# A change to a kernel

A Trainium2 kernel in raw Bass. Each change is traced through the code before it is run; then its result is given, and at the end why.

## The inputs

From the reference program:

~~~python
kernel_name = 'mk_dlrm_tower_d1_rec_r8_d1bef4'
~~~

The reference program's inputs, by name, type and shape:

~~~text
dense_ctx: float32 [2048, 16]
ids: int32 [2048, 26]
tbl_0: float32 [1250, 32]
tbl_1: float32 [1250, 32]
tbl_2: float32 [125000, 32]
tbl_3: float32 [125000, 32]
tbl_4: float32 [1000, 32]
tbl_5: float32 [1250, 32]
tbl_6: float32 [1250, 32]
tbl_7: float32 [1000, 32]
tbl_8: float32 [1250, 32]
tbl_9: float32 [1000, 32]
tbl_10: float32 [1250, 32]
tbl_11: float32 [12500, 32]
tbl_12: float32 [1250, 32]
tbl_13: float32 [12500, 32]
tbl_14: float32 [1250, 32]
tbl_15: float32 [125000, 32]
tbl_16: float32 [1250, 32]
tbl_17: float32 [1250, 32]
tbl_18: float32 [1250, 32]
tbl_19: float32 [1000, 32]
tbl_20: float32 [125000, 32]
tbl_21: float32 [12500, 32]
tbl_22: float32 [125000, 32]
tbl_23: float32 [12500, 32]
tbl_24: float32 [1000, 32]
tbl_25: float32 [1250, 32]
W_top1: float32 [272, 512]
b_top1: float32 [512]
W_top2: float32 [512, 256]
b_top2: float32 [256]
W_top3: float32 [256, 1]
L0_rec_W1: float32 [128, 26, 26]
L0_rec_b1: float32 [128]
L0_rec_W2: float32 [128, 128, 26]
L0_rec_b2: float32 [128]
~~~

## The kernel

This version passes the check below.

~~~python
from contextlib import ExitStack
import concourse.bass as bass
from concourse import mybir
fp32 = mybir.dt.float32
int32 = mybir.dt.int32
ALU = mybir.AluOpType
ACT = mybir.ActivationFunctionType
NP = 128
B, F, K = 2048, 26, 32
H = 128
ND = 16
N1, N2 = 512, 256
TILES = B // NP
Q = NP // K
GROUPS = NP // Q
HALF = GROUPS // 2
UNIT = 4
UNITS = GROUPS // UNIT
BANK = 512
HF = F // 2
def tri(r):
    return r * (r + 1) // 2
NPAIR = tri(HF)
CONST = NPAIR
FIELD0 = 96
ROWS = FIELD0 + HF
ONE = F
TS = F + 1
PACK4 = [(0, 4), (4, 7)]
PACK2 = (7, 10)
PLAIN = (10, HF)
CROSS = [(0, 4), (4, 7), (7, 10), (10, 13)]
P4, P2, PX = 0, 4, 7
NPACK = PX + 4
V_ONE = 0
V_CROSS = 2
V_OTHER = V_CROSS + 4
V_PLAIN = V_OTHER + F
V_P4 = V_PLAIN + 2 * (HF - PLAIN[0])
V_P2 = V_P4 + 4
NV = V_P2 + 3
K4, K2, KX = 96 + tri(7), 64 + tri(10), 96 + HF
def build(nc, dense_ctx, ids, tables, W_top1, b_top1, W_top2, b_top2, W_top3, W1, b1, W2, b2, out):
    ctx = ExitStack()
    with ctx:
        def sb(name, shape, dt=fp32):
            return ctx.enter_context(nc.sbuf_tensor(name, shape, dt))
        def sem(name):
            return ctx.enter_context(nc.semaphore(name))
        idx = [sb(f"idx{n}", [NP, F], int32) for n in range(2)]
        emb = [sb(f"emb{n}", [NP, F * K]) for n in range(2)]
        embT = [sb(f"embT{n}", [NP, F * GROUPS]) for n in range(2)]
        diag = sb("diag", [NP, 2, GROUPS, Q, F + 1])
        PAIRS_SIZE, PACK_SIZE = 2 * HALF * 2 * ROWS, 2 * NPACK * NP
        work = sb("work", [NP, PAIRS_SIZE + PACK_SIZE])
        pairs = work[:, 0:PAIRS_SIZE].rearrange("p (n g c x) -> p n g c x", n=2, g=HALF, c=2)
        packs = work[:, PAIRS_SIZE:PAIRS_SIZE + PACK_SIZE].rearrange("p (n s b) -> p n s b", n=2, s=NPACK)
        t_area = sb("t_area", [NP, 2 * 2 * TS * NP])
        tsum = t_area[:, :].rearrange("p (n s b) -> p n s b", n=2, s=2 * TS)
        v = sb("v", [NP, NV, H])
        ident = sb("ident", [NP, NP])
        top1 = sb("top1", [NP, 2, N1])
        top1d = sb("top1d", [K, N1])
        top2 = sb("top2", [NP, N1 // NP, N2])
        top3 = sb("top3", [NP, N2 // NP])
        bias2 = sb("bias2", [NP, N2 // NP])
        b2k = sb("b2k", [NP, 1])
        denseT = sb("denseT", [K, B])
        z = sb("z", [NP, 2, NP])
        h1 = sb("h1", [NP, N1 // NP, NP])
        h2 = sb("h2", [NP, N2 // NP, NP])
        y = sb("y", [1, B])
        moved = work[:, 0:F * F * HF].rearrange("p (c x y z) -> p c x y z", c=2, x=HF, y=F)
        assert F * F * HF <= PAIRS_SIZE + PACK_SIZE
        cut = [0]
        def part_of_t_area(size):
            cut[0] += size
            assert cut[0] <= 2 * 2 * TS * NP
            return t_area[:, cut[0] - size:cut[0]]
        w2raw = part_of_t_area(H * F).rearrange("p (i m) -> p i m", m=F)
        w2T = part_of_t_area(F * H).rearrange("p (m h) -> p m h", h=H)
        extra = part_of_t_area(2 * F * NPAIR).rearrange("p (c y x) -> p c y x", c=2, y=F)
        w1raw = part_of_t_area(F * F).rearrange("p (r c) -> p r c", c=F)
        w1p = part_of_t_area(2 * (NPAIR + 1)).rearrange("p (c x) -> p c x", c=2)
        w1s = part_of_t_area(2 * F * HF).rearrange("p (c y z) -> p c y z", c=2, y=F)
        dense, dense_q = (v[:, s:s + TILES * K // H, :].rearrange("p s (t c) -> p (s t) c", c=K) for s in (0, 4))
        psum = ctx.enter_context(nc.psum_tensor("psum", [NP, 8, BANK], fp32))
        z_ps, h1_ps, h2_ps, y_ps = (psum[:, n, :] for n in range(4, 8))
        w1_in, w2_in, b1_in, b2_in = sem("w1_in"), sem("w2_in"), sem("b1_in"), sem("b2_in")
        dense_in, top_in = sem("dense_in"), sem("top_in")
        idx_in = [sem(f"idx_in{n}") for n in range(2)]
        gathered = [sem(f"gathered{n}") for n in range(2)]
        ident_zero, ident_ready = sem("ident_zero"), sem("ident_ready")
        dense_pad = sem("dense_pad")
        dve_own = sem("dve_own")
        sym_ready = sem("sym_ready")
        prep_full = sem("prep_full")
        prep_out = sem("prep_out")
        extra_ready = sem("extra_ready")
        consts_ready = sem("consts_ready")
        embT_ready, diag_ready = sem("embT_ready"), sem("diag_ready")
        pairs_ready = sem("pairs_ready")
        packs_ready = sem("packs_ready")
        t_full, t_out = sem("t_full"), sem("t_out")
        z_full, z_out = sem("z_full"), sem("z_out")
        h1_full, h1_out = sem("h1_full"), sem("h1_out")
        h2_full, h2_out = sem("h2_full"), sem("h2_out")
        y_full, y_out = sem("y_full"), sem("y_out")
        stored = sem("stored")
        ROWS_IN = 16 * F
        w2T_jobs = [range(m, min(m + 4, F)) for m in range(0, F, 4)]
        v_jobs = []
        for c in range(2):
            for nu in range(0, HF, 4):
                v_jobs.append([("other", c, a, V_OTHER + c * HF + a, CONST + 1, 0) for a in range(nu, min(nu + 4, HF))])
        for c in range(2):
            own = []
            for j, (lo, hi) in enumerate(PACK4):
                own += [("own", c, mu, V_P4 + mu - lo, tri(mu + 1), 32 * (2 * c + j)) for mu in range(lo, hi)]
            own += [("own", c, mu, V_P2 + mu - PACK2[0], tri(mu + 1), 64 * c) for mu in range(*PACK2)]
            own += [("own", c, mu, V_PLAIN + c * (HF - PLAIN[0]) + mu - PLAIN[0], tri(mu + 1), 0) for mu in range(*PLAIN)]
            v_jobs += [own[n:n + 4] for n in range(0, len(own), 4)]
        for j, (lo, hi) in enumerate(CROSS):
            v_jobs.append([("cross", 0, nu, V_CROSS + nu - lo, HF, 32 * j) for nu in range(lo, hi)])
        v_jobs.append([("one", c, 0, V_ONE + c, NPAIR + 1 - c, 0) for c in range(2)])
        AFTER_W2T = len(w2T_jobs)
        AFTER_MOVED = AFTER_W2T + F
        PREPS = AFTER_MOVED + len(v_jobs)
        def prep_bank(n):
            return psum[:, 4 + n % 4, :]
        block = ctx.enter_context(nc.Block())
        @block.sync
        def _(eng):
            def load_idx(t, n):
                eng.dma_start(idx[n][:, :], ids[bass.ts(t, NP), :]).then_inc(idx_in[n], 16)
            load_idx(0, 0)
            load_idx(1, 1)
            eng.dma_start(w2raw.rearrange("p i m -> p (i m)"), W2.rearrange("h i m -> h (i m)")).then_inc(w2_in, 16)
            eng.dma_start(w1raw.rearrange("p r c -> p (r c)"), W1.rearrange("h r c -> h (r c)")).then_inc(w1_in, 16)
            for c in range(2):
                eng.dma_start(w1p[:, c, NPAIR:NPAIR + 1], b1.rearrange("(h o) -> h o", o=1)).then_inc(b1_in, 16)
            eng.dma_start(b2k[:, :], b2.rearrange("(h o) -> h o", o=1)).then_inc(b2_in, 16)
            eng.wait_ge(dense_pad, 1)
            eng.dma_start(dense[:, :, 0:ND], dense_ctx.rearrange("(t p) c -> p t c", p=NP)).then_inc(dense_in, 16)
            eng.dma_start(top1[:, :, :], W_top1[0:2 * H, :].rearrange("(a p) n -> p a n", p=NP)).then_inc(top_in, 16)
            eng.dma_start(top1d[0:ND, :], W_top1[2 * H:2 * H + ND, :]).then_inc(top_in, 16)
            eng.dma_start(top1d[ND:ND + 1, :], b_top1.rearrange("(o n) -> o n", o=1)).then_inc(top_in, 16)
            eng.dma_start(top2[:, :, :], W_top2.rearrange("(a p) n -> p a n", p=NP)).then_inc(top_in, 16)
            eng.dma_start(top3[:, :], W_top3.rearrange("(p a) o -> p (a o)", p=NP)).then_inc(top_in, 16)
            eng.dma_start(bias2[:, :], b_top2.rearrange("(p a) -> p a", p=NP)).then_inc(top_in, 16)
            with eng.Fori(1, TILES // 2) as i:
                for n in range(2):
                    eng.wait_ge(gathered[n], ROWS_IN * i)
                    load_idx(2 * i + n, n)
            eng.wait_ge(y_out, TILES)
            eng.dma_start(out.rearrange("b o -> o b"), y[:, :]).then_inc(stored, 16)
            eng.wait_ge(stored, 16)
        LOADS_TOP = 6
        @block.gpsimd
        def _(eng):
            eng.memset(ident[:, :], 0.0).then_inc(ident_zero, 1)
            eng.wait_ge(ident_zero, 1)
            eng.affine_select(out=ident[:, :], in_=ident[:, :], compare_op=ALU.not_equal, fill=1.0, base=0,
                              pattern=[[-1, NP]], channel_multiplier=1).then_inc(ident_ready, 1)
            def gather(i, n):
                eng.wait_ge(idx_in[n], 16 * i + 16)
                eng.nop(nofuse=True)
                for f in range(F):
                    eng.indirect_dma_start(
                        emb[n][:, f * K:(f + 1) * K], None, tables[f],
                        bass.IndirectOffsetOnAxis(ap=idx[n][:, f:f + 1], axis=0),
                    ).then_inc(gathered[n], 16)
            gather(0, 0)
            gather(0, 1)
            with eng.Fori(1, TILES // 2) as i:
                for n in range(2):
                    eng.wait_ge(embT_ready, 2 * i + n - 1)
                    gather(i, n)
        @block.vector
        def _(eng):
            own = 0
            nc.vector.memset(dense, 1.0).then_inc(dense_pad, 1)
            nc.vector.memset(extra, 0.0)
            nc.vector.memset(diag[:, :, :, :, :], 0.0).then_inc(dve_own, 1)
            own += 1
            eng.wait_ge(dve_own, own)
            for q in range(Q):
                part = slice(K * q, K * q + K)
                nc.vector.memset(diag[part, :, :, q, ONE], 1.0)
            eng.wait_ge(w1_in, 16)
            diagonal = w1raw.rearrange("p r c -> p (r c)")[:, 0:F * F:F + 1]
            nc.vector.tensor_scalar(diagonal, diagonal, 0.5, None, ALU.mult).then_inc(dve_own, 1)
            own += 1
            eng.wait_ge(dve_own, own)
            w1t = w1raw.rearrange("p r c -> p c r")
            for c in range(2):
                mine = slice(HF * c, HF * c + HF)
                for o in range(2):
                    rows = slice(HF * (c ^ o), HF * (c ^ o) + HF)
                    nc.vector.tensor_tensor(w1s[:, c, HF * o:HF * o + HF, :], w1raw[:, rows, mine],
                                            w1t[:, rows, mine], ALU.add)
                for r in range(HF):
                    rows, cols = HF * c + r, slice(HF * c, HF * c + r + 1)
                    last = nc.vector.tensor_tensor(w1p[:, c, tri(r):tri(r) + r + 1], w1raw[:, rows, cols],
                                                   w1t[:, rows, cols], ALU.add)
            last.then_inc(sym_ready, 1)
            eng.wait_ge(dense_in, 16)
            nc.vector.transpose(dense_q.rearrange("p t c -> p (t c)"), dense.rearrange("p t c -> p (t c)"))\
                .then_inc(dve_own, 1)
            own += 1
            eng.wait_ge(dve_own, own)
            for q in range(Q):
                dst = denseT[0:ND + 1, :].rearrange("p (t q g) -> p q t g", q=Q, g=GROUPS)[:, q]
                last = nc.vector.tensor_copy(dst, dense_q[K * q:K * q + ND + 1, :, :])
            last.then_inc(dve_own, 1)
            own += 1
            eng.wait_ge(dve_own, own)
            nc.vector.memset(v[:, :, :], 0.0)
            eng.wait_ge(b2_in, 16)
            nc.vector.tensor_scalar(b2k[:, :], b2k[:, :], float(K), None, ALU.mult).then_inc(consts_ready, 1)
            eng.wait_ge(prep_out, AFTER_MOVED)
            for c in range(2):
                m = moved[:, c]
                halves = bass.AP(m.tensor, m.offset, [list(m.ap[0]), [F * HF + 1, HF], [HF, F]])
                last = nc.vector.tensor_scalar(halves, halves, 0.5, None, ALU.mult)
            last.then_inc(dve_own, 1)
            own += 1
            eng.wait_ge(dve_own, own)
            for c in range(2):
                by_x = moved[:, c].rearrange("p x y z -> p y z x")
                for r in range(HF):
                    at = tri(r)
                    last = nc.vector.tensor_tensor(extra[:, c, r + 1:F, at:at + r + 1], moved[:, c, r, r + 1:F, 0:r + 1],
                                                   by_x[:, r + 1:F, r, 0:r + 1], ALU.add)
                    if r:
                        last = nc.vector.tensor_copy(extra[:, c, r, at:at + r], by_x[:, r, r, 0:r])
            last.then_inc(extra_ready, 1)
            eng.wait_ge(extra_ready, 1)
            nc.vector.memset(pairs[:, :, :, 0, CONST:FIELD0], 1.0)
            nc.vector.memset(pairs[:, :, :, 1, CONST:ROWS], 1.0)
            nc.vector.memset(packs, 0.0).then_inc(dve_own, 1)
            own += 1
            eng.wait_ge(dve_own, own)
            def tile(t, i, n):
                eng.wait_ge(gathered[n], ROWS_IN * i + ROWS_IN)
                if not (isinstance(t, int) and t < 2):
                    eng.wait_ge(diag_ready, t - 1)
                nc.vector.transpose(embT[n][:, :], emb[n][:, :]).then_inc(embT_ready, 1)
                eng.wait_ge(embT_ready, t + 1)
                e = embT[n][:, :].rearrange("p (m g) -> p g m", g=GROUPS)
                for half in range(2):
                    if not (isinstance(t, int) and t < 1):
                        eng.wait_ge(t_full, UNITS * t - UNITS + (UNITS // 2) * (half + 1))
                    g = slice(HALF * half, HALF * half + HALF)
                    for c in range(2):
                        for r in range(HF):
                            f = HF * c + r
                            nc.vector.tensor_tensor(pairs[:, half, :, c, tri(r):tri(r) + r + 1], e[:, g, HF * c:f + 1],
                                                    e[:, g, f:f + 1].broadcast_to([NP, HALF, r + 1]), ALU.mult)
                    nc.vector.tensor_copy(pairs[:, half, :, 0, FIELD0:ROWS], e[:, g, 0:HF]).then_inc(pairs_ready, 1)
                if not (isinstance(t, int) and t < 2):
                    eng.wait_ge(z_full, t - 1)
                eng.wait_ge(t_out, UNITS * t + UNITS)
                for c in range(2):
                    s = c * TS + c * HF
                    for j, (lo, hi) in enumerate(PACK4):
                        at = 32 * (2 * c + j)
                        nc.vector.tensor_copy(packs[at:at + tri(hi), n, P4:P4 + hi - lo, :],
                                              tsum[0:tri(hi), n, s + lo:s + hi, :])
                    lo, hi = PACK2
                    nc.vector.tensor_copy(packs[64 * c:64 * c + tri(hi), n, P2:P2 + hi - lo, :],
                                          tsum[0:tri(hi), n, s + lo:s + hi, :])
                for j, (lo, hi) in enumerate(CROSS):
                    last = nc.vector.tensor_copy(packs[32 * j:32 * j + HF, n, PX:PX + hi - lo, :],
                                                 tsum[FIELD0:ROWS, n, HF + lo:HF + hi, :])
                last.then_inc(packs_ready, 1)
            tile(0, 0, 0)
            tile(1, 0, 1)
            with eng.Fori(1, TILES // 2) as i:
                for n in range(2):
                    tile(2 * i + n, i, n)
        @block.scalar
        def _(eng):
            for n, ms in enumerate(w2T_jobs):
                eng.wait_ge(prep_full, n + 1)
                nc.scalar.copy(w2T[:, ms[0]:ms[-1] + 1, :].rearrange("p m h -> p (m h)"),
                               prep_bank(n)[:, 0:len(ms) * H]).then_inc(prep_out, 1)
            for x in range(F):
                n = AFTER_W2T + x
                eng.wait_ge(prep_full, n + 1)
                nc.scalar.copy(moved[:, x // HF, x % HF].rearrange("p y z -> p (y z)"), prep_bank(n)[:, 0:F * HF])\
                    .then_inc(prep_out, 1)
            eng.wait_ge(consts_ready, 1)
            for n, job in enumerate(v_jobs, AFTER_MOVED):
                eng.wait_ge(prep_full, n + 1)
                if job[0][0] == "own" or job[0][0] == "one":
                    for a, (_, _, _, s, rows, at) in enumerate(job):
                        last = nc.scalar.copy(v[at:at + rows, s, :], prep_bank(n)[0:rows, a * H:(a + 1) * H])
                else:
                    _, _, _, s, rows, at = job[0]
                    last = nc.scalar.copy(v[at:at + rows, s:s + len(job), :].rearrange("p s h -> p (s h)"),
                                          prep_bank(n)[0:rows, 0:len(job) * H])
                last.then_inc(prep_out, 1)
            def fill_diag(t, n):
                eng.wait_ge(embT_ready, t + 1)
                if not (isinstance(t, int) and t < 2):
                    eng.wait_ge(t_full, UNITS * t - UNITS)
                for q in range(Q):
                    part = slice(K * q, K * q + K)
                    last = nc.scalar.copy(diag[part, n, :, q, 0:F],
                                          embT[n][part, :].rearrange("p (m g) -> p g m", g=GROUPS))
                last.then_inc(diag_ready, 1)
            def unit_out(t, n, u):
                if u == 0 and not (isinstance(t, int) and t < 2):
                    eng.wait_ge(z_full, t - 1)
                    eng.wait_ge(packs_ready, t - 1)
                eng.wait_ge(t_full, UNITS * t + u + 1)
                src = psum[0:ROWS, 2 * (u % 2):2 * (u % 2) + 2, :].rearrange("p a (b c) -> p (a b) c", b=2)
                src = src[:, :, 0:Q * 2 * TS].rearrange("p g (q s) -> p g q s", q=Q)
                dst = tsum[0:ROWS, n].rearrange("p s (q g) -> p g q s", q=Q)[:, UNIT * u:UNIT * u + UNIT]
                nc.scalar.copy(dst, src).then_inc(t_out, 1)
            def z_move(t):
                if not (isinstance(t, int) and t < 1):
                    eng.wait_ge(h1_full, t)
                eng.wait_ge(z_full, t + 1)
                nc.scalar.copy(z[:, 0, :], z_ps[:, 0:NP])
                nc.scalar.activation(z[:, 1, :], z_ps[:, NP:2 * NP], ACT.Identity, bias=b2k[:, 0:1]).then_inc(z_out, 1)
            def h1_move(t):
                if not (isinstance(t, int) and t < 1):
                    eng.wait_ge(h2_full, t)
                eng.wait_ge(h1_full, t + 1)
                nc.scalar.activation(h1[:, :, :].rearrange("p a b -> p (a b)"), h1_ps, ACT.Relu).then_inc(h1_out, 1)
            def h2_move(t):
                if not (isinstance(t, int) and t < 1):
                    eng.wait_ge(y_full, t)
                eng.wait_ge(h2_full, t + 1)
                for a in range(N2 // NP):
                    last = nc.scalar.activation(h2[:, a, :], h2_ps[:, a * NP:(a + 1) * NP], ACT.Relu,
                                                bias=bias2[:, a:a + 1])
                last.then_inc(h2_out, 1)
            def y_move(t):
                eng.wait_ge(y_full, t + 1)
                nc.scalar.copy(y[0:1, bass.ts(t, NP)], y_ps[0:1, 0:NP]).then_inc(y_out, 1)
            def step(t, n):
                known = isinstance(t, int)
                if not known or t < TILES:
                    for u in range(UNITS // 2):
                        unit_out(t, n, u)
                if not known or t >= 2:
                    h1_move(t - 2)
                if not known or t < TILES:
                    for u in range(UNITS // 2, UNITS):
                        unit_out(t, n, u)
                if not known or t >= 2:
                    h2_move(t - 2)
                if not known or t + 1 < TILES:
                    fill_diag(t + 1, 1 - n)
                if not known or 1 <= t <= TILES:
                    z_move(t - 1)
                if not known or t >= 2:
                    y_move(t - 2)
            eng.wait_ge(top_in, 16 * LOADS_TOP)
            fill_diag(0, 0)
            for t in range(4):
                step(t, t % 2)
            with eng.Fori(2, TILES // 2 - 1) as i:
                for n in range(2):
                    step(2 * i + n, n)
            for t in range(TILES - 2, TILES + 2):
                step(t, t % 2)
        @block.tensor
        def _(eng):
            def free_bank(n):
                if n >= 4:
                    eng.wait_ge(prep_out, n - 3)
            eng.wait_ge(ident_ready, 1)
            eng.wait_ge(w2_in, 16)
            for n, ms in enumerate(w2T_jobs):
                free_bank(n)
                for a, m in enumerate(ms):
                    last = nc.tensor.transpose(prep_bank(n)[:, a * H:(a + 1) * H], w2raw[:, :, m], ident[:, :])
                last.then_inc(prep_full, 1)
            eng.wait_ge(sym_ready, 1)
            for x in range(F):
                n = AFTER_W2T + x
                eng.wait_ge(prep_out, max(n - 3, x // 4 + 1))
                nc.tensor.matmul(prep_bank(n)[:, 0:F * HF], w2T[:, x, :],
                                 w1s[:, x // HF].rearrange("p y z -> p (y z)"),
                                 start=True, stop=True).then_inc(prep_full, 1)
            eng.wait_ge(b1_in, 32)
            eng.wait_ge(extra_ready, 1)
            for n, job in enumerate(v_jobs, AFTER_MOVED):
                free_bank(n)
                for a, (what, c, third, _, rows, _) in enumerate(job):
                    dst = prep_bank(n)[0:rows, a * H:(a + 1) * H]
                    if what == "one":
                        last = nc.tensor.matmul(dst, w1p[:, c, 0:rows], ident[:, :], start=True, stop=True)
                    elif what == "cross":
                        last = nc.tensor.matmul(dst, w1s[:, c, HF + third, 0:rows], ident[:, :], start=True, stop=True)
                    else:
                        y_local = third + HF * (what == "other")
                        m = HF * c + third if what == "own" else HF * (1 - c) + third
                        nc.tensor.matmul(dst, w1p[:, c, 0:rows], w2T[:, m, :], start=True, stop=False)
                        pr = min(rows, NPAIR)
                        last = nc.tensor.matmul(prep_bank(n)[0:pr, a * H:(a + 1) * H], extra[:, c, y_local, 0:pr],
                                                ident[:, :], start=False, stop=True)
                last.then_inc(prep_full, 1)
            def t_units(t, n, half):
                eng.wait_ge(pairs_ready, 2 * t + half + 1)
                if half == 0:
                    eng.wait_ge(diag_ready, t + 1)
                for u in range(half * UNITS // 2, (half + 1) * UNITS // 2):
                    if not (isinstance(t, int) and UNITS * t + u < 2):
                        eng.wait_ge(t_out, UNITS * t + u - 1)
                    for j in range(UNIT):
                        g = UNIT * u + j
                        at = (j % 2) * (BANK // 2)
                        dst = psum[0:ROWS, 2 * (u % 2) + j // 2, at:at + Q * 2 * TS]
                        dst = dst.rearrange("p (q s) -> p q s", q=Q)
                        for c in range(2):
                            last = nc.tensor.matmul(dst[:, :, c * TS:(c + 1) * TS], pairs[:, half, g % HALF, c, :],
                                                    diag[:, n, g, :, :], start=True, stop=True)
                    last.then_inc(t_full, 1)
            def cin(t, n):
                eng.wait_ge(packs_ready, t + 1)
                if isinstance(t, int) and t == 0:
                    eng.wait_ge(prep_out, PREPS)
                else:
                    eng.wait_ge(z_out, t)
                terms = [(V_ONE + c, tsum, c * TS + ONE, NPAIR + 1 - c) for c in range(2)]
                terms += [(V_CROSS + a, packs, PX + a, KX) for a in range(4)]
                for a, (s, src, slot, rows) in enumerate(terms):
                    nc.tensor.matmul(z_ps[:, 0:NP], v[0:rows, s, :], src[0:rows, n, slot, :],
                                     start=(a == 0), stop=(a == len(terms) - 1))
                terms = []
                for c in range(2):
                    terms += [(V_OTHER + c * HF + nu, tsum, c * TS + (1 - c) * HF + nu, CONST + 1) for nu in range(HF)]
                    terms += [(V_PLAIN + c * (HF - PLAIN[0]) + mu - PLAIN[0], tsum, c * TS + c * HF + mu, NPAIR)
                              for mu in range(*PLAIN)]
                terms += [(V_P4 + a, packs, P4 + a, K4) for a in range(4)]
                terms += [(V_P2 + a, packs, P2 + a, K2) for a in range(3)]
                for a, (s, src, slot, rows) in enumerate(terms):
                    last = nc.tensor.matmul(z_ps[:, NP:2 * NP], v[0:rows, s, :], src[0:rows, n, slot, :],
                                            start=(a == 0), stop=(a == len(terms) - 1))
                last.then_inc(z_full, 1)
            def layer1(t):
                eng.wait_ge(z_out, t + 1)
                if not (isinstance(t, int) and t < 1):
                    eng.wait_ge(h1_out, t)
                for a in range(N1 // NP):
                    dst = h1_ps[:, a * NP:(a + 1) * NP]
                    cols = slice(a * NP, (a + 1) * NP)
                    for s in range(2):
                        nc.tensor.matmul(dst, top1[:, s, cols], z[:, s, :], start=(s == 0), stop=False)
                    last = nc.tensor.matmul(dst, top1d[0:ND + 1, cols], denseT[0:ND + 1, bass.ts(t, NP)],
                                            start=False, stop=True)
                last.then_inc(h1_full, 1)
            def layer2(t):
                eng.wait_ge(h1_out, t + 1)
                if not (isinstance(t, int) and t < 1):
                    eng.wait_ge(h2_out, t)
                for a in range(N2 // NP):
                    for s in range(N1 // NP):
                        last = nc.tensor.matmul(h2_ps[:, a * NP:(a + 1) * NP], top2[:, s, a:N2:N2 // NP],
                                                h1[:, s, :], start=(s == 0), stop=(s == N1 // NP - 1))
                last.then_inc(h2_full, 1)
            def layer3(t):
                eng.wait_ge(h2_out, t + 1)
                if not (isinstance(t, int) and t < 1):
                    eng.wait_ge(y_out, t)
                for s in range(N2 // NP):
                    last = nc.tensor.matmul(y_ps[0:1, 0:NP], top3[:, s:s + 1], h2[:, s, :],
                                            start=(s == 0), stop=(s == N2 // NP - 1))
                last.then_inc(y_full, 1)
            def step(t, n):
                known = isinstance(t, int)
                if not known or t < TILES:
                    t_units(t, n, 0)
                if not known or t >= 2:
                    layer1(t - 2)
                if not known or t < TILES:
                    t_units(t, n, 1)
                if not known or t >= 2:
                    layer2(t - 2)
                if not known or 1 <= t <= TILES:
                    cin(t - 1, 1 - n)
                if not known or t >= 2:
                    layer3(t - 2)
            eng.wait_ge(consts_ready, 1)
            eng.wait_ge(top_in, 16 * LOADS_TOP)
            for t in range(4):
                step(t, t % 2)
            with eng.Fori(2, TILES // 2) as i:
                for n in range(2):
                    step(2 * i + n, n)
            for t in range(TILES, TILES + 2):
                step(t, t % 2)
def kernel(**inputs):
    import numpy as np
    import concourse.bacc as bacc
    from concourse.bass_utils import run_bass_kernel_spmd
    nc = bacc.Bacc("TRN2", target_bir_lowering=False, num_devices=1)
    arrays = {}
    def dram(name):
        a = np.ascontiguousarray(inputs[name])
        arrays[f"in_{name}"] = a
        return nc.dram_tensor(f"in_{name}", a.shape, mybir.dt.from_np(a.dtype), kind="ExternalInput").ap()
    out = nc.dram_tensor("out_y", (B, 1), fp32, kind="ExternalOutput").ap()
    build(nc, dram("dense_ctx"), dram("ids"), [dram(f"tbl_{f}") for f in range(F)],
          dram("W_top1"), dram("b_top1"), dram("W_top2"), dram("b_top2"), dram("W_top3"),
          dram("L0_rec_W1"), dram("L0_rec_b1"), dram("L0_rec_W2"), dram("L0_rec_b2"), out)
    r = run_bass_kernel_spmd(nc, [arrays], core_ids=[0])
    return r.results[0]["out_y"]
~~~

## The check

Each version is built for the chip and then run in the instruction-level simulator with its race detector on. The run must end, and the outputs must be finite and agree with the reference within bounds. A version can fail by a data race, a semaphore race, a deadlock, NaN or inf, wrong values, a read of memory that it has not written, or a refusal by the build. The simulator fills memory that was never written with NaN and refuses most reads of bytes that still belong to an earlier tile. The race detector takes semaphore waits and drains, with what follows from them, as order. Queue order serves between TensorE's matmuls and transposes, except in the row-tile case below; on another engine it does not order a compute instruction's write after an earlier compute instruction's read, whatever the distance. It also counts as data races, when nothing orders them, two engines on one PSUM bank and 32-partition quadrant, reads included; two matmuls from different row tiles of one tiling mode into one bank and quadrant; and two Pool instructions in which different Q7 cores both read or both write the same 16 partitions, the cores being counted from each operand's start partition. A wait on an engine's compute instruction covers its earlier compute instructions. Most reads of SBUF or PSUM bytes last written under another tensor's name are refused, padding included.

## Change 1, to the kernel above

~~~diff
--- before.py
+++ after.py
@@ -72,17 +72,19 @@
         y = sb("y", [1, B])
         moved = work[:, 0:F * F * HF].rearrange("p (c x y z) -> p c x y z", c=2, x=HF, y=F)
         assert F * F * HF <= PAIRS_SIZE + PACK_SIZE
-        cut = [0]
-        def part_of_t_area(size):
-            cut[0] += size
-            assert cut[0] <= 2 * 2 * TS * NP
-            return t_area[:, cut[0] - size:cut[0]]
-        w2raw = part_of_t_area(H * F).rearrange("p (i m) -> p i m", m=F)
-        w2T = part_of_t_area(F * H).rearrange("p (m h) -> p m h", h=H)
-        extra = part_of_t_area(2 * F * NPAIR).rearrange("p (c y x) -> p c y x", c=2, y=F)
-        w1raw = part_of_t_area(F * F).rearrange("p (r c) -> p r c", c=F)
-        w1p = part_of_t_area(2 * (NPAIR + 1)).rearrange("p (c x) -> p c x", c=2)
-        w1s = part_of_t_area(2 * F * HF).rearrange("p (c y z) -> p c y z", c=2, y=F)
+        T_SIZE = 2 * TS * NP
+        cut = [0, 0]
+        def part_of_tsum(n, size):
+            cut[n] += size
+            assert cut[n] <= T_SIZE
+            return t_area[:, n * T_SIZE + cut[n] - size:n * T_SIZE + cut[n]]
+        w2raw = part_of_tsum(0, H * F).rearrange("p (i m) -> p i m", m=F)
+        w1raw = part_of_tsum(0, F * F).rearrange("p (r c) -> p r c", c=F)
+        w2T = part_of_tsum(1, F * H).rearrange("p (m h) -> p m h", h=H)
+        w1p = part_of_tsum(1, 2 * (NPAIR + 1)).rearrange("p (c x) -> p c x", c=2)
+        w1s = [part_of_tsum(1, F * HF).rearrange("p (y z) -> p y z", y=F) for c in range(2)]
+        extra0 = sb("extra0", [NP, F, NPAIR])
+        extra = [extra0[:, :, :], part_of_tsum(1, F * NPAIR).rearrange("p (y x) -> p y x", y=F)]
         dense, dense_q = (v[:, s:s + TILES * K // H, :].rearrange("p s (t c) -> p (s t) c", c=K) for s in (0, 4))
         psum = ctx.enter_context(nc.psum_tensor("psum", [NP, 8, BANK], fp32))
         z_ps, h1_ps, h2_ps, y_ps = (psum[:, n, :] for n in range(4, 8))
@@ -135,8 +137,8 @@
                 eng.dma_start(idx[n][:, :], ids[bass.ts(t, NP), :]).then_inc(idx_in[n], 16)
             load_idx(0, 0)
             load_idx(1, 1)
+            eng.dma_start(w1raw.rearrange("p r c -> p (r c)"), W1.rearrange("h r c -> h (r c)")).then_inc(w1_in, 16)
             eng.dma_start(w2raw.rearrange("p i m -> p (i m)"), W2.rearrange("h i m -> h (i m)")).then_inc(w2_in, 16)
-            eng.dma_start(w1raw.rearrange("p r c -> p (r c)"), W1.rearrange("h r c -> h (r c)")).then_inc(w1_in, 16)
             for c in range(2):
                 eng.dma_start(w1p[:, c, NPAIR:NPAIR + 1], b1.rearrange("(h o) -> h o", o=1)).then_inc(b1_in, 16)
             eng.dma_start(b2k[:, :], b2.rearrange("(h o) -> h o", o=1)).then_inc(b2_in, 16)
@@ -180,13 +182,6 @@
         def _(eng):
             own = 0
             nc.vector.memset(dense, 1.0).then_inc(dense_pad, 1)
-            nc.vector.memset(extra, 0.0)
-            nc.vector.memset(diag[:, :, :, :, :], 0.0).then_inc(dve_own, 1)
-            own += 1
-            eng.wait_ge(dve_own, own)
-            for q in range(Q):
-                part = slice(K * q, K * q + K)
-                nc.vector.memset(diag[part, :, :, q, ONE], 1.0)
             eng.wait_ge(w1_in, 16)
             diagonal = w1raw.rearrange("p r c -> p (r c)")[:, 0:F * F:F + 1]
             nc.vector.tensor_scalar(diagonal, diagonal, 0.5, None, ALU.mult).then_inc(dve_own, 1)
@@ -197,13 +192,19 @@
                 mine = slice(HF * c, HF * c + HF)
                 for o in range(2):
                     rows = slice(HF * (c ^ o), HF * (c ^ o) + HF)
-                    nc.vector.tensor_tensor(w1s[:, c, HF * o:HF * o + HF, :], w1raw[:, rows, mine],
+                    nc.vector.tensor_tensor(w1s[c][:, HF * o:HF * o + HF, :], w1raw[:, rows, mine],
                                             w1t[:, rows, mine], ALU.add)
                 for r in range(HF):
                     rows, cols = HF * c + r, slice(HF * c, HF * c + r + 1)
                     last = nc.vector.tensor_tensor(w1p[:, c, tri(r):tri(r) + r + 1], w1raw[:, rows, cols],
                                                    w1t[:, rows, cols], ALU.add)
             last.then_inc(sym_ready, 1)
+            nc.vector.memset(diag[:, :, :, :, :], 0.0).then_inc(dve_own, 1)
+            own += 1
+            eng.wait_ge(dve_own, own)
+            for q in range(Q):
+                part = slice(K * q, K * q + K)
+                nc.vector.memset(diag[part, :, :, q, ONE], 1.0)
             eng.wait_ge(dense_in, 16)
             nc.vector.transpose(dense_q.rearrange("p t c -> p (t c)"), dense.rearrange("p t c -> p (t c)"))\
                 .then_inc(dve_own, 1)
@@ -215,14 +216,15 @@
             last.then_inc(dve_own, 1)
             own += 1
             eng.wait_ge(dve_own, own)
-            nc.vector.memset(v[:, :, :], 0.0)
+            nc.vector.memset(v[:, V_CROSS:V_CROSS + 4, :], 0.0)
+            nc.vector.memset(v[:, V_P4:V_P2 + 3, :], 0.0)
             eng.wait_ge(b2_in, 16)
             nc.vector.tensor_scalar(b2k[:, :], b2k[:, :], float(K), None, ALU.mult).then_inc(consts_ready, 1)
             eng.wait_ge(prep_out, AFTER_MOVED)
             for c in range(2):
-                m = moved[:, c]
-                halves = bass.AP(m.tensor, m.offset, [list(m.ap[0]), [F * HF + 1, HF], [HF, F]])
-                last = nc.vector.tensor_scalar(halves, halves, 0.5, None, ALU.mult)
+                for x in range(HF):
+                    halves = moved[:, c, x, x:F, x]
+                    last = nc.vector.tensor_scalar(halves, halves, 0.5, None, ALU.mult)
             last.then_inc(dve_own, 1)
             own += 1
             eng.wait_ge(dve_own, own)
@@ -230,10 +232,11 @@
                 by_x = moved[:, c].rearrange("p x y z -> p y z x")
                 for r in range(HF):
                     at = tri(r)
-                    last = nc.vector.tensor_tensor(extra[:, c, r + 1:F, at:at + r + 1], moved[:, c, r, r + 1:F, 0:r + 1],
+                    last = nc.vector.tensor_tensor(extra[c][:, r + 1:F, at:at + r + 1], moved[:, c, r, r + 1:F, 0:r + 1],
                                                    by_x[:, r + 1:F, r, 0:r + 1], ALU.add)
+                    nc.vector.memset(extra[c][:, r, at + r:at + r + 1], 0.0)
                     if r:
-                        last = nc.vector.tensor_copy(extra[:, c, r, at:at + r], by_x[:, r, r, 0:r])
+                        last = nc.vector.tensor_copy(extra[c][:, r, at:at + r], by_x[:, r, r, 0:r])
             last.then_inc(extra_ready, 1)
             eng.wait_ge(extra_ready, 1)
             nc.vector.memset(pairs[:, :, :, 0, CONST:FIELD0], 1.0)
@@ -288,19 +291,19 @@
             for x in range(F):
                 n = AFTER_W2T + x
                 eng.wait_ge(prep_full, n + 1)
-                nc.scalar.copy(moved[:, x // HF, x % HF].rearrange("p y z -> p (y z)"), prep_bank(n)[:, 0:F * HF])\
-                    .then_inc(prep_out, 1)
-            eng.wait_ge(consts_ready, 1)
-            for n, job in enumerate(v_jobs, AFTER_MOVED):
-                eng.wait_ge(prep_full, n + 1)
-                if job[0][0] == "own" or job[0][0] == "one":
-                    for a, (_, _, _, s, rows, at) in enumerate(job):
-                        last = nc.scalar.copy(v[at:at + rows, s, :], prep_bank(n)[0:rows, a * H:(a + 1) * H])
-                else:
-                    _, _, _, s, rows, at = job[0]
-                    last = nc.scalar.copy(v[at:at + rows, s:s + len(job), :].rearrange("p s h -> p (s h)"),
-                                          prep_bank(n)[0:rows, 0:len(job) * H])
-                last.then_inc(prep_out, 1)
+                nc.scalar.copy(moved[:, x // HF, x % HF, x % HF:F, :].rearrange("p y z -> p (y z)"),
+                               prep_bank(n)[:, 0:(F - x % HF) * HF]).then_inc(prep_out, 1)
+            def v_out():
+                for n, job in enumerate(v_jobs, AFTER_MOVED):
+                    eng.wait_ge(prep_full, n + 1)
+                    if job[0][0] == "own" or job[0][0] == "one":
+                        for a, (_, _, _, s, rows, at) in enumerate(job):
+                            last = nc.scalar.copy(v[at:at + rows, s, :], prep_bank(n)[0:rows, a * H:(a + 1) * H])
+                    else:
+                        _, _, _, s, rows, at = job[0]
+                        last = nc.scalar.copy(v[at:at + rows, s:s + len(job), :].rearrange("p s h -> p (s h)"),
+                                              prep_bank(n)[0:rows, 0:len(job) * H])
+                    last.then_inc(prep_out, 1)
             def fill_diag(t, n):
                 eng.wait_ge(embT_ready, t + 1)
                 if not (isinstance(t, int) and t < 2):
@@ -360,8 +363,13 @@
                 if not known or t >= 2:
                     y_move(t - 2)
             eng.wait_ge(top_in, 16 * LOADS_TOP)
+            eng.wait_ge(consts_ready, 1)
             fill_diag(0, 0)
-            for t in range(4):
+            for u in range(UNITS):
+                unit_out(0, 0, u)
+            v_out()
+            fill_diag(1, 1)
+            for t in range(1, 4):
                 step(t, t % 2)
             with eng.Fori(2, TILES // 2 - 1) as i:
                 for n in range(2):
@@ -384,27 +392,28 @@
             for x in range(F):
                 n = AFTER_W2T + x
                 eng.wait_ge(prep_out, max(n - 3, x // 4 + 1))
-                nc.tensor.matmul(prep_bank(n)[:, 0:F * HF], w2T[:, x, :],
-                                 w1s[:, x // HF].rearrange("p y z -> p (y z)"),
+                nc.tensor.matmul(prep_bank(n)[:, 0:(F - x % HF) * HF], w2T[:, x, :],
+                                 w1s[x // HF][:, x % HF:F, :].rearrange("p y z -> p (y z)"),
                                  start=True, stop=True).then_inc(prep_full, 1)
-            eng.wait_ge(b1_in, 32)
-            eng.wait_ge(extra_ready, 1)
-            for n, job in enumerate(v_jobs, AFTER_MOVED):
-                free_bank(n)
-                for a, (what, c, third, _, rows, _) in enumerate(job):
-                    dst = prep_bank(n)[0:rows, a * H:(a + 1) * H]
-                    if what == "one":
-                        last = nc.tensor.matmul(dst, w1p[:, c, 0:rows], ident[:, :], start=True, stop=True)
-                    elif what == "cross":
-                        last = nc.tensor.matmul(dst, w1s[:, c, HF + third, 0:rows], ident[:, :], start=True, stop=True)
-                    else:
-                        y_local = third + HF * (what == "other")
-                        m = HF * c + third if what == "own" else HF * (1 - c) + third
-                        nc.tensor.matmul(dst, w1p[:, c, 0:rows], w2T[:, m, :], start=True, stop=False)
-                        pr = min(rows, NPAIR)
-                        last = nc.tensor.matmul(prep_bank(n)[0:pr, a * H:(a + 1) * H], extra[:, c, y_local, 0:pr],
-                                                ident[:, :], start=False, stop=True)
-                last.then_inc(prep_full, 1)
+            def make_v():
+                eng.wait_ge(b1_in, 32)
+                eng.wait_ge(extra_ready, 1)
+                for n, job in enumerate(v_jobs, AFTER_MOVED):
+                    free_bank(n)
+                    for a, (what, c, third, _, rows, _) in enumerate(job):
+                        dst = prep_bank(n)[0:rows, a * H:(a + 1) * H]
+                        if what == "one":
+                            last = nc.tensor.matmul(dst, w1p[:, c, 0:rows], ident[:, :], start=True, stop=True)
+                        elif what == "cross":
+                            last = nc.tensor.matmul(dst, w1s[c][:, HF + third, 0:rows], ident[:, :], start=True, stop=True)
+                        else:
+                            y_local = third + HF * (what == "other")
+                            m = HF * c + third if what == "own" else HF * (1 - c) + third
+                            nc.tensor.matmul(dst, w1p[:, c, 0:rows], w2T[:, m, :], start=True, stop=False)
+                            pr = min(rows, NPAIR)
+                            last = nc.tensor.matmul(prep_bank(n)[0:pr, a * H:(a + 1) * H], extra[c][:, y_local, 0:pr],
+                                                    ident[:, :], start=False, stop=True)
+                    last.then_inc(prep_full, 1)
             def t_units(t, n, half):
                 eng.wait_ge(pairs_ready, 2 * t + half + 1)
                 if half == 0:
@@ -488,7 +497,9 @@
                     layer3(t - 2)
             eng.wait_ge(consts_ready, 1)
             eng.wait_ge(top_in, 16 * LOADS_TOP)
-            for t in range(4):
+            step(0, 0)
+            make_v()
+            for t in range(1, 4):
                 step(t, t % 2)
             with eng.Fori(2, TILES // 2) as i:
                 for n in range(2):
~~~

### Trace

1. Hunks in order.
 - Layout: `t_area` is cut per half. Half 0 holds `w2raw`, `w1raw`; half 1 holds `w2T`, `w1p`, two `w1s`, `extra[1]`. `extra0` is a new SBUF tensor.
 - Sync: the W1 load is issued before the W2 load.
 - Vector: the full `extra` memset goes, and the `diag` memsets move after `sym_ready`. The full `v` memset becomes two slot ranges. The halving becomes one instruction per `x`. Single-column memsets of `extra[c]` are added.
 - Scalar: `moved` copies only `y >= x`. `v_out` runs after tile 0's `unit_out`s. `fill_diag(1, 1)` follows, and `consts_ready` is awaited before `fill_diag(0, 0)`.
 - Tensor: `moved` matmuls are narrower, and `make_v()` follows `step(0, 0)`.

2. Space. `T_SIZE` = 2*27*128 = 6912. Half 0 takes 3328+676 = 4004. Half 1 takes 3328+184+338+338+2366 = 6554. Both asserts hold. The SBUF tensors before the change add up to 189924 bytes per partition. `extra0` adds 26*91*4 = 9464, giving 199388, against about 208 KiB = 212992 usable by the Trainium skill's SBUF page. It fits with 13 KB spare.

3. Does any Vector counter break from the move? `dve_own` is now 1 after the diagonal scaling, 2 after the `diag` memset, 3 after the transpose, 4 after the `denseT` copies. Each wait uses the running `own`, so the values match. The ones in `diag[..., ONE]` still follow their wait. They precede `consts_ready`, which PE awaits before `step(0, 0)` and ACT now awaits before `fill_diag(0, 0)`.

4. `moved` with `y < x` unwritten: is it read? Halving uses `moved[:, c, x, x:F, x]`, so y >= x. The add reads `moved[:, c, r, r + 1:F, 0:r + 1]`, y > x. `by_x[:, r + 1:F, r, 0:r + 1]` is x <= r < y. The copy `by_x[:, r, r, 0:r]` has x < r = y. For x=0 the bank holds 26*13 = 338 columns, for x=12 it holds 14*13 = 182, and source and destination sizes agree. The dropped elements have no reader.

5. `extra[c]` without its memset. "other" jobs have y = 13..25 and 91 columns; every r = 0..12 writes `r + 1:F`, so all are written. "own" jobs have y = mu and `tri(mu + 1)` columns. Blocks r < mu come from the add. Block r = mu comes from the copy (r columns) plus `memset(extra[c][:, r, at + r:at + r + 1], 0.0)`. For mu=0 that is the one memset column; for mu=12 it is 12 copied plus one. The last signalled instruction is the r=12 copy, after every memset. Complete.

6. Can the new order deadlock? PE `step(0, 0)` needs `pairs_ready` 1 and 2 and `diag_ready` 1. Vector reaches tile 0 after `extra_ready`, which needs `prep_out` = AFTER_MOVED = 7+26 = 33. ACT produces those first. ACT then fills diag 0 and runs four `unit_out`s, `t_full` 1..4, while PE waits `t_out` 1 and 2 at units 2 and 3. `make_v` then pairs with `v_out`, and its bank waits of n-3 match. `fill_diag(1, 1)` gives `diag_ready` 2 for `step(1, 1)`. `cin(0, 0)` waits `prep_out` = PREPS, reached by `v_out`. No cycle.

7. Does tile 0 overwrite live preparation data? `unit_out(0, 0, u)` writes half 0, over `w2raw` and `w1raw`. The PE transposes precede `t_full` in PE's order, and Vector's `w1raw` reads precede `consts_ready`. `make_v` reads only half 1, `extra0` and `ident`. Half 1 is overwritten by `unit_out(1, 1, 0)` after `t_full` >= 5, which follows `make_v`. Psum banks 0-3 and 4-7 stay apart. Ordered.

8. Removed zeroing of `v`. Slots: V_ONE 0-1, V_CROSS 2-5, V_OTHER 6-31, V_PLAIN 32-37, V_P4 38-41, V_P2 42-44. The new memsets cover `V_CROSS:V_CROSS + 4` = 2-5 and `V_P4:V_P2 + 3` = 38-44. Slots 0-1 are read over rows 92 and 91 and are written over the same counts. V_OTHER is read over `CONST + 1` = 92 rows and written over 92. Those need no zeros.

9. Do the plain slots need zeros? The jobs give `("own", c, mu, V_PLAIN + ..., tri(mu + 1), 0)` for mu 10, 11, 12, so ACT writes 66, 78 and 91 rows. `cin` reads with `(V_PLAIN + ..., tsum, c * TS + c * HF + mu, NPAIR)`, 91 rows each, through `v[0:rows, s, :]`. So slots 32 and 35 are read on partitions 66..90, and slots 33 and 36 on 78..90, with no job writing there.

10. Could another writer of `v` have filled them? `dense` occupies slots 0-3 and `dense_q` 4-7, as TILES*K//H = 4. Nothing else writes `v`. Those bytes were covered only by the removed `memset(v[:, :, :], 0.0)`. The first reader is the second matmul group of `cin(0, 0)`, in PE `step(1, 1)`. The memory holds the NaN fill, and even a zero in `tsum` would not cancel it.

11. Other zero padding: K4 = 96+28 = 124, K2 = 64+55 = 119, KX = 109 rows lie in slots that are still cleared, and `packs` keeps its memset. These are sound.

12. Ranking: no deadlock, space or ordering fault appears before `cin(0, 0)`. That matmul is expected, on every schedule, to read never-written rows of the four V_PLAIN slots. NaN in `z_ps` would be its consequence, so the unwritten read is forecast as the first failure, with NaN as the other possible report.

Verdict before the run: it reads memory that it has not written, or goes out of bounds (chance of passing: 3 in 100).

### Result

The version read memory that it had not written, or went out of bounds.

~~~text
RuntimeError: Attempt to read data for sbuf tensor v (id: 15) accessed memory that's partially uninitialized
~~~

## Trying a fix

Steps 9 and 10 found it: tensor v in the message is the one whose slots 32, 33, 35 and 36 keep never-written rows that `cin` reads to 91. Clearing from `V_PLAIN` supplies them and leaves the readers and other slots alone.

~~~diff
--- before.py
+++ after.py
@@ -218,5 +218,5 @@
             eng.wait_ge(dve_own, own)
             nc.vector.memset(v[:, V_CROSS:V_CROSS + 4, :], 0.0)
-            nc.vector.memset(v[:, V_P4:V_P2 + 3, :], 0.0)
+            nc.vector.memset(v[:, V_PLAIN:V_P2 + 3, :], 0.0)
             eng.wait_ge(b2_in, 16)
             nc.vector.tensor_scalar(b2k[:, :], b2k[:, :], float(K), None, ALU.mult).then_inc(consts_ready, 1)
~~~

The second memset now covers slots 32 to 44, so every plain row up to 91 is written. It precedes `consts_ready`, which ACT awaits before its copies into `v`. Slots 0 to 7, with `dense` and `dense_q`, are untouched by the wider range. No space or semaphore count changes. What remains is a fault hidden behind the first read, perhaps in the reuse of `t_area` by early tiles; the orders traced there appear closed. Chance of passing: 90 in 100.

The patched version passed the check.

The run confirms that clearing from `V_PLAIN` closes the read, and that nothing behind it fails the check; the patched version was not run on a chip. It is a cure. It gives up part of the narrowed clear: six more slots are zeroed. "leaves the readers and other slots alone" is false of slots 34 and 37: the wider range clears them too, though ACT writes all 91 rows that are read there.

## Why change 1 failed

The deciding rule is the check's: no read of memory that was never written. Before the change the full clear of `v` protected these lines: the padded rows met zero weights, so the extra products were zero.

A chip could be harmed too, by the code's arithmetic: leftover SBUF contents would be multiplied by `tsum` rows and added into `z_ps`. The resulting values are not run.

The trace in hindsight. Steps 9 and 10 decided it, and the run of the patched version bears them out. Two steps have false counts. Step 6 says "four `unit_out`s, while" with "`t_full` 1..4" and "`t_out` 1 and 2 at units 2 and 3": GROUPS = 32 and UNIT = 4 give UNITS = 8, so there are eight, `t_full` 1..8, with waits of 1 to 6 at units 2 to 7. Step 7 says "`t_full` >= 5": `UNITS * t + u + 1` is 9 for `unit_out(1, 1, 0)`. Both conclusions stand with the right numbers, since 9 comes only after `make_v`. The space total of 199388 bytes recounts correctly. The pass of the patched version settles, for the simulator, the doubts over order, space, `moved` and `extra`.

To carry over. When a full clear is narrowed to some slots, compare for every slot left out the rows its producer writes with the rows its consumer reads; rows that a padded read count takes in beyond the producer's need the clear, another write or a shorter read count.
